# A change to a kernel

A Trainium2 kernel in raw Bass. Each change is traced through the code before it is run; then its result is given, and at the end why.

## The inputs

The reference program's inputs, by name, type and shape:

~~~text
x: float32 [3125, 128]
src: int32 [103125]
dst: int32 [103125]
edge_type_4: int32 [103125]
L0_gnn_layer_reg: float32 [10]
L1_gnn_W_msg: float32 [512, 128]
L1_gnn_b_msg: float32 [512]
L1_gnn_w_ih: float32 [384, 128]
L1_gnn_w_hh: float32 [384, 128]
L1_gnn_b_ih: float32 [384]
L1_gnn_b_hh: float32 [384]
~~~

## The kernel

This version passes the check below. Parts that the changes do not touch are left out, as marked.

~~~python
from contextlib import ExitStack
import numpy as np
import concourse.bass as bass
from concourse import mybir
DT = mybir.dt
F32, F16, F8, I32, U8 = DT.float32, DT.float16, DT.float8e4, DT.int32, DT.uint8
ALU = mybir.AluOpType
ACT = mybir.ActivationFunctionType
AX = mybir.AxisListType
ds = bass.ds
N = 3125
E = 103125
F = 128
TILES = 25
Q = N // TILES
CH = 125
NCH = E // CH
ROWS = 75
PER = NCH // ROWS
W = 8
QB = Q + 1
PAD = NCH + W + 7
CA = TILES * TILES
TYPES = 4
HOPS = 10
STEPS = 4
ALPHA = 0.1
EPS = 1e-5
ONE = 1024
UNIT = 512.0
BOUND = 11.4
MAGIC = 12582912.0
SIZES = [4, 4, 4, 4, 3, 3, 3]
START = [sum(SIZES[:k]) for k in range(7)]
BLOCKS = len(SIZES)
BLOCK_OF = [k for k, n in enumerate(SIZES) for _ in range(n)]
RING = 5
PS0 = 12
DIGITS = 5
LOADS = (TYPES + 1) * DIGITS
BIG = CA * 128
TILE_BYTES = TILES * 128
LO, MANY, LOWBITS = 0, QB, 0x03030303
class Chain:
    def __init__(self, eng, sem):
        self.eng, self.sem, self.base, self.k = eng, sem, 0, 0
    def __call__(self, ins):
        self.k += 1
        ins.then_inc(self.sem, 1)
        self.eng.wait_ge(self.sem, self.base + self.k)
    def loop(self, i, per):
        self.start, self.per = self.base + self.k, per
        self.base, self.k = self.start + i * per, 0
    def done(self, count):
        assert self.k == self.per, (self.k, self.per)
        self.base, self.k = self.start + count * self.per, 0
def build(nc, x, src, dst, edge_type, layer_reg, w_msg, b_msg, w_ih, w_hh, b_ih, b_hh, out):
    scr_mm = nc.dram_tensor("chunk_minmax", (2, NCH), F32).ap()
    scr_win = nc.dram_tensor("windows", (2, QB), I32).ap()
    packed_dram = nc.dram_tensor("packed_counts", (128, BIG), U8).ap()
    x2_dram = nc.dram_tensor("x_after_hops", (Q, TILES * F), F32).ap()
    digits_dram = nc.dram_tensor("digit_counts", (LOADS, 128, BIG), U8).ap()
    ctx = ExitStack()
    with ctx:
        def sb(name, shape, dt, where=None):
            return (where or ctx).enter_context(nc.sbuf_tensor(name, shape, dt))
        def sem(name):
            return ctx.enter_context(nc.semaphore(name))
# ... lines 69 to 103 left out
        windows = sb("windows_row", [1, 2 * QB], I32)
        flag = sb("flag", [1, 1], I32)
        scrap = sb("scrap", [128, 1], I32)
        ones16 = sb("ones16", [128, 128], F16)
# ... lines 108 to 126 left out
            gate_z = sb("gate_z", [128, 512], F32, b)
# ... lines 128 to 171 left out
        ps = ctx.enter_context(nc.psum_tensor("ps", [128, 8, 512], F32))
# ... lines 173 to 186 left out
        s_ps_free, s_flagq = sem("pair_free"), sem("excess_noted")
        s_built, s_flag, s_flagp, s_flagi = sem("counts_built"), sem("excess_reduced"), sem("excess_summed"), sem("flag_made")
        s_packed = sem("packed_stored")
        s_deg, s_degd = sem("degrees_summed"), sem("degrees_made")
# ... lines 191 to 200 left out
        s_ld, s_sacc, s_epi = sem("tile_loaded"), sem("tile_summed"), sem("tile_finished")
        s_ld_m, s_sacc_m, s_epi_m = sem("typed_tile_loaded"), sem("typed_tile_summed"), sem("embedding_tile_made")
        s_x2b, s_otr, s_res, s_out = sem("x2_back"), sem("embedding_back"), sem("result_made"), sem("out_stored")
        block = ctx.enter_context(nc.Block())
# ... lines 205 to 207 left out
        def _(sp):
# ... lines 209 to 220 left out
            for k in range(5):
                sp.dma_start(packed_dram[:, k * BIG // 5:(k + 1) * BIG // 5],
                             big2[:, k * BIG // 5:(k + 1) * BIG // 5]).then_inc(s_packed, 16)
            sp.wait_ge(s_flagi, 1)
            over_any = sp.value_load(flag[0:1, 0:1], min_val=0, max_val=1)
            sp.wait_ge(s_packed, 80)
            sp.dma_start(x_again[0:Q, :, :].rearrange("p c f -> p (c f)"), x_v).then_inc(s_xa, 16)
# ... lines 228 to 246 left out
        def _(pool):
# ... lines 248 to 268 left out
            def stage(n, q, b):
                lo = pool.value_load(windows[0:1, ds(q, 1)], min_val=0, max_val=NCH)
                pool.wait_ge(s_hot, W * n + W)
                pool.tensor_tensor(win[0:CH, b, 0, :], tab[0:CH, 0, ds(lo, W)], q_off[0:CH, ds(q, 1)].broadcast_to([CH, W]), ALU.subtract)
                pool.tensor_copy(win[0:CH, b, 1:3, :], tab[0:CH, 1:3, ds(lo, W)]).then_inc(s_wst, 1)
            with pool.Fori(0, QB // 2) as i:
                stage(2 * i, 2 * i, 0)
                stage(2 * i + 1, 2 * i + 1, 1)
            pool.wait_ge(s_flagi, 1)
            with pool.If(pool.value_load(flag[0:1, 0:1], min_val=0, max_val=1) > 0):
                with pool.Fori(0, LOADS) as load:
                    with pool.Fori(0, QB // 2) as i:
# ... lines 281 to 300 left out
        def _(act):
# ... lines 302 to 311 left out
            def root(n):
                act.wait_ge(s_sq, n)
                act.activation(rs[0:Q, 1, :], rs[0:Q, 0, :], ACT.Sqrt).then_inc(s_sqr, 1)
# ... lines 315 to 323 left out
            def summed(n, q):
                act.wait_ge(s_hot_used, W * n + 2 * W)
                act.reg_add(extras, extras, act.value_load(windows[0:1, ds(q + MANY, 1)], min_val=0, max_val=NCH))
                act.wait_ge(s_more_used, act.snap(extras))
                act.wait_ge(s_flagq, n + 1)
            def evacuate(q, b):
                summed(q, q)
                act.activation(big1[:, :].rearrange("p (n q) -> p n q", q=128)[:, :, ds(q, 1)].rearrange("p n q -> p (n q)"),
                               pairs[b], ACT.Copy, scale=1.0 / ONE)
                act.activation(junk[:, b, :], pairs[b], ACT.Relu, bias=neg_lim[:, 0:1],
                               accum_out=over[:, ds(q, 1)]).then_inc(s_flagq, 1)
            with act.Fori(0, QB // 2) as i:
                evacuate(2 * i, 0)
                evacuate(2 * i + 1, 1)
            act.wait_ge(s_flagi, 1)
            over_any = act.value_load(flag[0:1, 0:1], min_val=0, max_val=1)
            with act.If(over_any > 0):
                act.wait_ge(s_tables, 1)
# ... lines 342 to 353 left out
                               ps[:, k, 0:SIZES[k] * Q].rearrange("p (c q) -> p c q", q=Q), ACT.Relu).then_inc(s_emb, 1)
            def high(s):
                for a in range(TILES):
                    act.wait_ge(s_mfull, TILES * s + a + 2)
                    act.activation(m_parts[0:Q, a, 0, :], m_full[0:Q, a % 2, :], ACT.Copy).then_inc(s_hi, 1)
            def update(turn, n, bank):
                act.activation(r_t[:, bank, 0:n], ps[:, bank, 0:n], ACT.Copy, scale=mscale[:, 1:2]).then_inc(s_rt, 1)
                act.wait_ge(s_grz, turn + 1)
                act.activation(gate_r[:, 0:n], ps[:, 2, 0:n], ACT.Sigmoid, bias=bias_rz[:, 0:1]).then_inc(s_sig, 1)
                act.activation(gate_z[:, 0:n], ps[:, 3, 0:n], ACT.Sigmoid, bias=bias_rz[:, 1:2]).then_inc(s_sig, 1)
                act.wait_ge(s_ct, turn + 2)
                act.activation(cand[:, 0:n], cand_t[:, 0:n], ACT.Tanh, bias=bias_ih[:, 2:3]).then_inc(s_tanh, 1)
            with act.If(over_any > 0):
                with act.Fori(0, STEPS) as s:
                    high(s)
                    with act.Fori(0, TILES) as c:
                        act.wait_ge(s_sacc_m, TILES * s + c + 2)
                        update(TILES * s + c, Q, 0)
            with act.If(over_any < 1):
                with act.Fori(0, STEPS) as s:
                    high(s)
                    for k in range(BLOCKS):
                        act.wait_ge(s_slot_free, TYPES * (BLOCKS * s + k + 1) + 2)
                        update(BLOCKS * s + k, SIZES[k] * Q, k % 2)
        @block.tensor
        def _(pe):
            def wait_alone(sem, value):
                pe.wait_ge(sem, value)
                pe.ldweights(ones16[:, :], tile_position=(0, 0))
            pe.wait_ge(s_const, 2)
            pe.wait_ge(s_raw, 48)
            for t in range(10):
                last = pe.transpose(ps[:, 6 + t // 4 % 2, t % 4 * F:t % 4 * F + F] if t < 8 else
                                    ps[:, 5, (t - 8) * F:(t - 7) * F], w_raw[:, t, :], ident[:, :])
            last.then_inc(s_wtr, 1)
            for j in range(3):
                pe.wait_ge(s_key, j + 1)
                if j == 2:
                    pe.wait_ge(s_trc, 1)
                for k in range(PER):
                    col = k % 6 * ROWS
                    last = pe.transpose(ps[0:CH, j % 2 * 2 + k // 6, col:col + ROWS],
                                        edge_p[0:ROWS, j, k * CH:(k + 1) * CH], ident[0:ROWS, 0:ROWS])
                last.then_inc(s_tr, 1)
            pe.wait_ge(s_trc, 3)
            pe.wait_ge(s_win_in, 16)
            def count(n, q, b):
                first = ps[:, 2 * b, PS0:512]
                second = ps[:, 2 * b + 1, 0:CA - 512 + PS0]
                pe.wait_ge(s_ps_free, n + 1)
                pe.wait_ge(s_flagq, n + 1)
                for w in range(W):
                    pe.wait_ge(s_hot, W * n + w + 2 * W + 1)
                    pe.matmul(first, hot_place[0:CH, w, :], hot_pair[0:CH, w, 0:512 - PS0],
                              start=w == 0, stop=False, skip_group_check=True)
                    last = pe.matmul(second, hot_place[0:CH, w, :], hot_pair[0:CH, w, 512 - PS0:CA],
                                     start=w == 0, stop=w == W - 1, skip_group_check=True)
                    last.then_inc(s_hot_used, 1)
                many = pe.value_load(windows[0:1, ds(q + MANY, 1)], min_val=0, max_val=NCH)
                with pe.If(many > 0):
                    with pe.Fori(0, many):
                        pe.reg_add(extras, extras, 1)
                        pe.wait_ge(s_more, pe.snap(extras))
                        pe.matmul(first, hot_place[0:CH, W, :], hot_pair[0:CH, W, 0:512 - PS0],
                                  start=False, stop=False, skip_group_check=True)
                        pe.matmul(second, hot_place[0:CH, W, :], hot_pair[0:CH, W, 512 - PS0:CA],
                                  start=False, stop=False, skip_group_check=True).then_inc(s_more_used, 1)
            extras = pe.alloc_register("extras_seen")
            pe.reg_mov(extras, 0)
            pe.sem_inc(s_hot_used, W)
            with pe.Fori(0, QB // 2) as i:
                count(2 * i, 2 * i, 0)
                count(2 * i + 1, 2 * i + 1, 1)
            pe.wait_ge(s_flag, 1)
            pe.matmul(ps[0:1, 5, 32:33], over1[:, 0:1], onesf[:, 0:1], start=True, stop=True).then_inc(s_flagp, 1)
            pe.wait_ge(s_flagi, 1)
            over_any = pe.value_load(flag[0:1, 0:1], min_val=0, max_val=1)
            def tile_sum(turn, rhs, bank):
                pe.wait_ge(s_epi, turn + 1)
                wait_alone(s_ld, 16 * DIGITS * (turn + 1))
                for d in range(DIGITS):
                    for a in range(TILES):
                        last = pe.matmul(bank, tile_f8[0:Q, d, a, :], rhs(a), start=d == 0 and a == 0,
                                         stop=d == DIGITS - 1 and a == TILES - 1)
                last.then_inc(s_sacc, 1)
            with pe.If(over_any > 0):
                with pe.Fori(0, LOADS) as load:
                    with pe.Fori(0, QB // 2) as i:
                        for b in range(2):
                            count(QB * (load + 1) + 2 * i + b, 2 * i + b, b)
                pe.sem_inc(s_sacc, 1)
                pe.sem_inc(s_sacc_m, 1)
                with pe.Fori(0, TILES) as c:
                    tile_sum(c, lambda a: ones16[0:Q, 0:1], ps[:, 0, 0:1])
            with pe.If(over_any < 1):
                pe.wait_ge(s_built, 1)
                for c in range(TILES):
                    for a in range(TILES):
                        last = pe.matmul(ps[:, 6, c:c + 1], tot_f8[0:Q, c, a, :], ones16[0:Q, 0:1],
                                         start=a == 0, stop=a == TILES - 1, skip_group_check=True)
                last.then_inc(s_deg, 1)
            def both(parts, a):
                return parts[0:Q, a, :, :].rearrange("p h f -> p (h f)")
            with pe.If(over_any > 0):
                pe.wait_ge(s_parts, TILES)
                with pe.Fori(0, HOPS // 2) as i:
                    for par, parts in enumerate((parts0, parts1)):
                        with pe.Fori(0, TILES) as c:
                            tile_sum(TILES * (2 * i + par + 1) + c, lambda a: both(parts, a), ps[:, 0, 0:2 * F])
            ready = {0: TILES - 3, TILES - 3: TILES - 2, TILES - 2: TILES - 1, TILES - 1: TILES}
            with pe.If(over_any < 1):
                with pe.Fori(0, HOPS // 2) as i:
                    for n in range(2 * TILES):
                        par, c = divmod(n, TILES)
                        wait_alone(s_ring, 2 * TILES * i + n + 1)
                        for a in range(TILES):
                            if c == 0 and a in ready:
                                wait_alone(s_parts, 2 * TILES * i + par * TILES + ready[a])
                            last = pe.matmul(ps[:, n % RING, 0:2 * F], tot_f8[0:Q, c, a, :],
                                             both((parts0, parts1)[par], a), start=a == 0, stop=a == TILES - 1)
                        last.then_inc(s_acc, 1)
            for k in range(BLOCKS):
                pe.wait_ge(s_nrm, START[k] + SIZES[k])
                for j in range(SIZES[k]):
                    last = pe.transpose(ps[:, k, j * Q:(j + 1) * Q], normed[0:Q, START[k] + j, :], ident[0:Q, 0:Q])
                last.then_inc(s_ntr, 1)
            pe.wait_ge(s_emb, BLOCKS)
            def message(s, a):
                pe.wait_ge(s_mfull, TILES * s + max(a, 1))
                pe.matmul(ps[0:Q, 6 + a % 2, :], emb[:, a, :], wt_msg[:, :], start=True, stop=True).then_inc(s_m, 1)
            def gates(turn, n, bank, e):
                r = r_t[:, bank, 0:n]
                pe.wait_ge(s_rt, turn + 2)
                pe.wait_ge(s_sig, 2 * turn + 1)
                pe.wait_ge(s_ct, turn + 1)
                for j in range(2):
                    pe.matmul(ps[:, 2 + j, 0:n], wt_ih[:, j * F:(j + 1) * F], r, start=True, stop=False)
                    last = pe.matmul(ps[:, 2 + j, 0:n], wt_hh[:, j * F:(j + 1) * F], e, start=False, stop=True)
                last.then_inc(s_grz, 1)
                pe.matmul(ps[:, 4, 0:n], wt_ih[:, 2 * F:3 * F], r, start=True, stop=True)
                pe.matmul(ps[:, 5, 0:n], wt_hh[:, 2 * F:3 * F], e, start=True, stop=True).then_inc(s_gn, 1)
            with pe.If(over_any > 0):
                with pe.Fori(0, STEPS) as s:
                    pe.wait_ge(s_epi_m, TILES * s + 1)
                    for a in range(TILES):
                        message(s, a)
                    wait_alone(s_mp, TILES * s + TILES + 1)
                    with pe.Fori(0, TILES) as c:
                        turn = TILES * s + c
                        pe.wait_ge(s_rt, turn + 1)
                        wait_alone(s_ld_m, 16 * TYPES * DIGITS * (turn + 1))
                        for t in range(TYPES):
                            for d in range(DIGITS):
                                for a in range(TILES):
                                    for h in range(2):
                                        last = pe.matmul(ps[:, 0, 0:Q], m_parts[0:Q, a, h, t * F:(t + 1) * F],
                                                         tile_f8[0:Q, t * DIGITS + d, a, 0:Q],
                                                         start=t == 0 and d == 0 and a == 0 and h == 0,
                                                         stop=t == TYPES - 1 and d == DIGITS - 1 and a == TILES - 1 and h == 1)
                        last.then_inc(s_sacc_m, 1)
                        gates(turn, Q, 0, emb[:, ds(c, 1), :].rearrange("p c q -> p (c q)"))
                pe.wait_ge(s_epi_m, TILES * STEPS + 1)
            with pe.If(over_any < 1):
                with pe.Fori(0, STEPS) as s:
                    def message_when_ready(a):
                        pe.wait_ge(s_emb, BLOCKS * s + BLOCK_OF[a] + 1)
                        message(s, a)
                    def gather(k, ts, a):
                        for t in ts:
                            for h in range(2):
                                last = pe.matmul(ps[:, k % 2, 0:SIZES[k] * Q], m_parts[0:Q, a, h, t * F:(t + 1) * F],
                                                 slots_f8[0:Q, t % 2, 0:SIZES[k], a, 0:Q],
                                                 start=a == 0 and t == 0 and h == 0,
                                                 stop=a == TILES - 1 and t == TYPES - 1 and h == 1)
                            if a == TILES - 1:
                                last.then_inc(s_slot_free, 1)
                    def block_gates(k):
                        gates(BLOCKS * s + k, SIZES[k] * Q, k % 2, emb[:, START[k]:START[k] + SIZES[k], :])
                    for k in range(BLOCKS):
                        used = TYPES * (BLOCKS * s + k)
                        if k == 0:
                            message_when_ready(0)
                            message_when_ready(1)
                            pe.wait_ge(s_rt, BLOCKS * s + 1)
                            pe.wait_ge(s_slot, used + 2)
                            for a in range(TILES):
                                if a + 2 < TILES:
                                    message_when_ready(a + 2)
                                wait_alone(s_mp, TILES * s + a + 2)
                                gather(k, (0, 1), a)
                            rest = (2, 3)
                        else:
                            pe.wait_ge(s_rt, BLOCKS * s + k)
                            rest = (0, 1, 2, 3)
                        for t in rest:
                            wait_alone(s_slot, used + t + 1)
                            for a in range(TILES):
                                gather(k, (t,), a)
                            if t == 0:
                                block_gates(k - 1)
                    block_gates(BLOCKS - 1)
                pe.wait_ge(s_emb, BLOCKS * (STEPS + 1))
            for k in range(BLOCKS):
                for j in range(SIZES[k]):
                    last = pe.transpose(ps[0:Q, k, j * F:(j + 1) * F], emb[:, START[k] + j, :], ident[:, :])
                last.then_inc(s_otr, 1)
        @block.vector
        def _(dve):
            steps, steps_g = Chain(dve, s_dve), Chain(dve, s_dve_g)
            def step(ins):
                steps(ins)
            TS, STT, TT = dve.tensor_scalar, dve.scalar_tensor_tensor, dve.tensor_tensor
            def rsqrt(value, plus, to, n):
                TS(rs[0:Q, 0, :], value, plus, None, ALU.add).then_inc(s_sq, 1)
                dve.wait_ge(s_sqr, n)
                step(dve.reciprocal(rs[0:Q, 2, :], rs[0:Q, 1, :]))
                step(TT(rs[0:Q, 3, :], rs[0:Q, 2, :], rs[0:Q, 2, :], ALU.mult))
                step(TT(rs[0:Q, 3, :], rs[0:Q, 3, :], rs[0:Q, 0, :], ALU.mult))
                step(TS(rs[0:Q, 3, :], rs[0:Q, 3, :], -0.5, 1.5, ALU.mult, ALU.add))
                step(TT(to, rs[0:Q, 3, :], rs[0:Q, 2, :], ALU.mult))
            dve.memset(tab[:, 0, :], -1e6)
            step(dve.memset(tab[:, 1:3, :], 0.0))
            dve.wait_ge(s_edges, 48)
            for j in range(3):
                last = dve.tensor_copy(edge_f[0:ROWS, j, :], edge_i[0:ROWS, j, :])
            step(last)
            by_chunk = edge_f[0:ROWS, 0, :].rearrange("p (k e) -> p k e", k=PER)
            dve.tensor_reduce(mm[0:ROWS, 0, :], by_chunk, AX.X, ALU.min)
            dve.tensor_reduce(mm[0:ROWS, 1, :], by_chunk, AX.X, ALU.max).then_inc(s_mm, 1)
            target, source, kind = (edge_f[0:ROWS, j, :] for j in range(3))
            key, place, weight = (edge_p[0:ROWS, j, :] for j in range(3))
            tmp = edge_t[0:ROWS, :]
            step(TS(place, source, -float(TILES // 2), 1.0 / TILES, ALU.add, ALU.mult))
            step(TS(place, place, MAGIC, -MAGIC, ALU.add, ALU.add))
            step(STT(out=tmp, in0=place, scalar=-float(TILES), in1=source, op0=ALU.mult, op1=ALU.add))
            STT(out=key, in0=target, scalar=float(TILES), in1=tmp, op0=ALU.mult, op1=ALU.add).then_inc(s_key, 2)
            step(TS(weight, kind, 1.0, 3.0, ALU.is_ge, ALU.mult))
            for t in (2, 3):
                step(TS(tmp, kind, float(t), 3.0 * 4 ** (t - 1), ALU.is_ge, ALU.mult))
                step(TT(weight, weight, tmp, ALU.add))
            TS(weight, weight, ONE + 1.0, None, ALU.add).then_inc(s_key, 1)
            for j in range(3):
                dve.wait_ge(s_tr, j + 1)
                to = tab[0:CH, j, 0:NCH].rearrange("e (p k) -> e k p", k=PER)
                for half, (lo, hi) in enumerate(((0, 6), (6, PER))):
                    last = dve.tensor_copy(to[:, lo:hi, :], ps[0:CH, j % 2 * 2 + half, 0:(hi - lo) * ROWS]
                                           .rearrange("e (k p) -> e k p", p=ROWS))
                last.then_inc(s_trc, 1)
            dve.wait_ge(s_mm_in, 16)
            dve.wait_ge(s_const, 10)
            step(TS(q25[:, 1:2], q25[:, 0:1], float(TILES - 1), None, ALU.add))
            h0, h1 = hit[0:QB, 0, :], hit[0:QB, 1, :]
            step(TS(h0, mmb[0:QB, 0, :], q25[0:QB, 1:2], None, ALU.is_le))
            step(STT(out=h1, in0=mmb[0:QB, 1, :], scalar=q25[0:QB, 0:1], in1=h0, op0=ALU.is_ge, op1=ALU.mult))
            step(STT(out=h0, in0=chunk[0:QB, :], scalar=1.0, in1=h1, op0=ALU.add, op1=ALU.mult))
            step(dve.tensor_reduce(lohi[0:QB, 1:2], h0, AX.X, ALU.max))
            step(STT(out=h0, in0=h1, scalar=-4.0 * NCH, in1=chunk[0:QB, :], op0=ALU.mult, op1=ALU.add))
            step(dve.tensor_reduce(lohi[0:QB, 0:1], h0, AX.X, ALU.min))
            step(TS(lohi[0:QB, 0:1], lohi[0:QB, 0:1], 4.0 * NCH, NCH - 1.0, ALU.add, ALU.min))
            step(TS(lohi[0:QB, 0:1], lohi[0:QB, 0:1], 0.0, None, ALU.max))
            step(TT(lohi[0:QB, 2:3], lohi[0:QB, 1:2], lohi[0:QB, 0:1], ALU.subtract))
            step(TS(lohi[0:QB, 2:3], lohi[0:QB, 2:3], -float(W), 0.0, ALU.add, ALU.max))
            dve.tensor_copy(win_i[0:QB, 0:1], lohi[0:QB, 0:1])
            dve.tensor_copy(win_i[0:QB, 1:2], lohi[0:QB, 2:3]).then_inc(s_win, 1)
            dve.wait_ge(s_x, 16)
            for c in range(TILES):
                step(dve.bn_stats(stat6[0:Q, c % 2, :], x_raw[0:Q, c, :]))
                last = dve.bn_aggr(stats[0:Q, c, :], stat6[0:Q, c % 2, :])
            step(last)
            rsqrt(stats[0:Q, :, 1], EPS, dis[0:Q, :], 1)
            for c in range(TILES):
                last = TS(hd[0:Q, c, :], x_raw[0:Q, c, :], stats[0:Q, c, 0:1], dis[0:Q, c:c + 1], ALU.subtract, ALU.mult)
            step(last)
            step(TS(hd[0:Q, :, :], hd[0:Q, :, :], 0.0, None, ALU.max))
            dve.wait_ge(s_small, 80)
            step(dve.memset(reg[:, HOPS:HOPS + 1], 0.0))
            TS(keep[:, :], reg[:, :], -1.0, 1.0, ALU.mult, ALU.add)
            step(TS(anchor[:, :], reg[:, :], ALPHA, None, ALU.mult))
            def magnitude(ap, of, by):
                step(TS(ap, of, by, None, ALU.mult))
                step(STT(out=ap, in0=ap, scalar=-1.0, in1=ap, op0=ALU.mult, op1=ALU.max))
            magnitude(grow[:, 0, :], reg[:, 0:HOPS], 1.0 - ALPHA)
            magnitude(grow[:, 1, :], keep[:, 0:HOPS], 1.0)
            step(TT(grow[:, 0, :], grow[:, 0, :], grow[:, 1, :], ALU.add))
            magnitude(grow[:, 1, :], anchor[:, 0:HOPS], BOUND)
            step(dve.memset(bnd[:, 0:1], BOUND))
            for h in range(HOPS):
                step(STT(out=bnd[:, h + 1:h + 2], in0=bnd[:, h:h + 1], scalar=grow[:, 0, h:h + 1],
                         in1=grow[:, 1, h:h + 1], op0=ALU.mult, op1=ALU.add))
            def powers(value, exponent, power, inverse):
                step(TS(exponent, value.bitcast(I32), 23, None, ALU.logical_shift_right))
                step(TS(exponent, exponent, -1.0, 268.0, ALU.mult, ALU.add))
                step(TS(exponent, exponent, 1.0, 253.0, ALU.max, ALU.min))
                step(TS(power, exponent, 23, None, ALU.logical_shift_left))
                step(TS(exponent, exponent, -1.0, 254.0, ALU.mult, ALU.add))
                step(TS(inverse, exponent, 23, None, ALU.logical_shift_left))
            powers(bnd[:, :], expo[:, :], scale[:, :], unscale[:, :])
            step(TS(gain[:, :], reg[:, 0:HOPS], (1.0 - ALPHA) * UNIT, None, ALU.mult))
            step(TT(gain[:, :], gain[:, :], unscale[:, 0:HOPS].bitcast(F32), ALU.mult))
            dve.wait_ge(s_raw, 48)
            step(dve.tensor_reduce(mbound[:, 0:4], w_raw[:, 0:4, :], AX.X, ALU.add, apply_absolute_value=True))
            magnitude(bias_nat[:, :], bias_nat[:, :], 1.0)
            step(STT(out=mbound[:, 0:4], in0=mbound[:, 0:4], scalar=BOUND * 1.001, in1=bias_nat[:, :],
                     op0=ALU.mult, op1=ALU.add))
            dve.tensor_reduce(mbound[:, 5:6], mbound[:, 0:4], AX.X, ALU.max).then_inc(s_bnd, 1)
            dve.wait_ge(s_bndr, 1)
            powers(mbound[:, 6:7], mexp[:, 0:1], mscale[:, 0:1].bitcast(I32), mexp[:, 1:2])
            step(TS(mscale[:, 1:2], mexp[:, 1:2].bitcast(F32), UNIT, None, ALU.mult))
            dve.wait_ge(s_wtr, 1)
            TS(wt_msg[:, :], ps[:, 6, :], mscale[:, 0:1], None, ALU.mult)
            TS(bias_msg[:, :], bias_msg[:, :], mscale[:, 0:1], None, ALU.mult)
            dve.tensor_copy(wt_ih[:, :], ps[:, 7, 0:3 * F])
            dve.tensor_copy(wt_hh[:, 0:F], ps[:, 7, 3 * F:4 * F])
            dve.tensor_copy(wt_hh[:, F:3 * F], ps[:, 5, 0:2 * F])
            step(TT(bias_rz[:, :], bias_ih[:, 0:2], bias_hh[:, 0:2], ALU.add))
            for m in (big1, big2):
                last = dve.memset(m[:, :].bitcast(DT.uint16).rearrange("p (n q) -> p n q", q=64)[:, :, 63:64], 0)
            step(last)
            dve.sem_inc(s_prep, 1)
            dve.sem_inc(s_ps_free, 2)
            dve.sem_inc(s_hot, 2 * W)
            dve.wait_ge(s_win_in, 16)
            made = dve.alloc_register("extras_made")
            dve.reg_mov(made, 0)
            made_g = dve.alloc_register("extras_made_by_type")
            dve.reg_mov(made_g, 0)
            dve.sem_inc(s_more_used, 1)
            dve.sem_inc(s_mfull, 1)
            dve.sem_inc(s_mp, 1)
            dve.sem_inc(s_ct, 1)
            def onehots(n, q, b, m=None):
                many = dve.value_load(windows[0:1, ds(q + MANY, 1)], min_val=0, max_val=NCH)
                dve.wait_ge(s_wst, n + 1)
                if m is not None:
                    weights = win[0:CH, b, 2, :]
                    steps_g(TS(weights, weights, want[0:CH, ds(m, 1)], every[0:CH, ds(m, 1)], ALU.is_equal, ALU.max))
                for w in range(W):
                    dve.wait_ge(s_hot_used, W * n + w + 1)
                    TS(hot_place[0:CH, w, :], iota_place[0:CH, :], win[0:CH, b, 1, w:w + 1], None, ALU.is_equal)
                    TS(hot_pair[0:CH, w, :], iota_pair[0:CH, :], win[0:CH, b, 0, w:w + 1],
                       win[0:CH, b, 2, w:w + 1], ALU.is_equal, ALU.mult).then_inc(s_hot, 1)
                with dve.If(many > 0):
                    lo = dve.value_load(windows[0:1, ds(q, 1)], min_val=0, max_val=NCH - 1)
                    with dve.Fori(0, many) as j:
                        dve.reg_add(made, made, 1)
                        dve.wait_ge(s_more_used, dve.snap(made))
                        col = nc.s_assert_within(lo + j + W, 0, PAD - 1)
                        TS(win_x[0:CH, 0:1], tab[0:CH, 0, ds(col, 1)], q_off[0:CH, ds(q, 1)], None, ALU.subtract)
                        dve.tensor_copy(win_x[0:CH, 1:3], tab[0:CH, 1:3, ds(col, 1)].rearrange("p j o -> p (j o)"))\
                           .then_inc(s_xs, 1)
                        dve.wait_ge(s_xs, dve.snap(made))
                        if m is not None:
                            TS(win_x[0:CH, 2:3], win_x[0:CH, 2:3], want[0:CH, ds(m, 1)], every[0:CH, ds(m, 1)],
                               ALU.is_equal, ALU.max).then_inc(s_xs_g, 1)
                            dve.reg_add(made_g, made_g, 1)
                            dve.wait_ge(s_xs_g, dve.snap(made_g))
                        TS(hot_place[0:CH, W, :], iota_place[0:CH, :], win_x[0:CH, 1:2], None, ALU.is_equal)
                        TS(hot_pair[0:CH, W, :], iota_pair[0:CH, :], win_x[0:CH, 0:1], win_x[0:CH, 2:3],
                           ALU.is_equal, ALU.mult).then_inc(s_more, 1)
            def pack(q, b):
                dve.wait_ge(s_flagq, q + 3)
                by_q = [m[:, :].rearrange("p (n q) -> p n q", q=128)[:, :, ds(q, 1)].rearrange("p n q -> p (n q)")
                        for m in (big1, big2)]
                return STT(out=by_q[1], in0=by_q[0], scalar=-float(ONE), in1=pairs[b], op0=ALU.mult, op1=ALU.add)\
                    .then_inc(s_ps_free, 1)
            onehots(0, 0, 0)
            with dve.Fori(0, QB // 2 - 1) as i:
                onehots(2 * i + 1, 2 * i + 1, 1)
                pack(2 * i, 0)
                onehots(2 * i + 2, 2 * i + 2, 0)
                pack(2 * i + 1, 1)
            onehots(QB - 1, QB - 1, 1)
            pack(QB - 2, 0)
            pack(QB - 1, 1)
            dve.wait_ge(s_ps_free, QB + 2)
            dve.sem_inc(s_built, 1)
            dve.wait_ge(s_flagq, QB + 2)
            dve.tensor_reduce(over1[:, 0:1], over[:, :], AX.X, ALU.max).then_inc(s_flag, 1)
            dve.wait_ge(s_flagp, 1)
            TS(flag[0:1, 0:1], ps[0:1, 5, 32:33], 0.0, None, ALU.is_gt).then_inc(s_flagi, 1)
            dve.wait_ge(s_flagi, 1)
            over_any = dve.value_load(flag[0:1, 0:1], min_val=0, max_val=1)
            with dve.If(over_any > 0):
                dve.wait_ge(s_packed, 80)
                for m in range(TYPES + 1):
                    dve.memset(want[:, m:m + 1], ONE + 4.0 ** m)
                    dve.memset(every[:, m:m + 1], float(m == TYPES))
                for d in range(DIGITS):
                    last = dve.memset(mask[:, d:d + 1], 15 << 4 * d)
                steps_g(last)
                dve.sem_inc(s_tables, 1)
                dve.sem_inc(s_epi, 1)
                dve.sem_inc(s_epi_m, 1)
                def wait_carrier():
                    dve.memset(scrap[:, :], 0)
                def digit(n, q, b, d):
                    dve.wait_ge(s_flagq, n + 3)
                    steps_g(TS(cnt_m[:, :], cnt_i[:, b, :], mask[:, ds(d, 1)], None, ALU.bitwise_and))
                    wait_carrier()
                    steps_g(TS(cnt_8[:, :], cnt_m[:, :], 1.0 / UNIT, None, ALU.mult, saturate=False))
                    steps_g(dve.tensor_copy(big1[:, :].rearrange("p (n q) -> p n q", q=128)[:, :, ds(q, 1)]
                                            .rearrange("p n q -> p (n q)"), cnt_8[:, :].bitcast(U8)))
                    dve.sem_inc(s_ps_free, 1)
                wait_carrier()
                with dve.Fori(0, TYPES + 1) as m:
                    steps_g.loop(m, 8 * DIGITS * (QB // 2))
                    outer = steps_g.base
                    with dve.Fori(0, DIGITS) as d:
                        with dve.Fori(0, QB // 2) as i:
                            steps_g.base, steps_g.k = outer + 8 * (QB // 2) * d + 8 * i, 0
                            for b in range(2):
                                n = QB * (m * DIGITS + d + 1) + 2 * i + b
                                onehots(n, 2 * i + b, b, m)
                                digit(n, 2 * i + b, b, d)
                            assert steps_g.k == 8
                        dve.wait_ge(s_plane, 16 * (m * DIGITS + d + 1))
                    steps_g.k = steps_g.per
                steps_g.done(TYPES + 1)
                with dve.Fori(0, TILES) as c:
                    dve.wait_ge(s_sacc, c + 2)
                    steps_g.loop(c, 1)
                    steps_g(TS(deg[0:Q, ds(c, 1)], ps[0:Q, 0, 0:1], UNIT, 1.0, ALU.mult, ALU.max))
                    dve.sem_inc(s_epi, 1)
                steps_g.done(TILES)
            with dve.If(over_any < 1):
                dve.wait_ge(s_deg, 1)
                TS(deg[0:Q, :], ps[0:Q, 6, 0:TILES], UNIT, 1.0, ALU.mult, ALU.max).then_inc(s_degd, 1)
                dve.wait_ge(s_degd, 1)
            step(dve.reciprocal(inv_deg[0:Q, :], deg[0:Q, :]))
            rsqrt(deg[0:Q, :], 0.0, dis[0:Q, :], 2)
            step(TT(sqd[0:Q, :], deg[0:Q, :], dis[0:Q, :], ALU.mult))
            for c in range(TILES):
                last = TS(hd[0:Q, c, :], hd[0:Q, c, :], dis[0:Q, c:c + 1], None, ALU.mult)
            step(last)
            def split(step, value, c, parts, power, rest=None):
                at = parts[0:Q, c, :, :] if isinstance(c, int) else parts[0:Q, ds(c, 1), :, :].rearrange("p c h f -> p (c h) f")
                step(TS(at[:, 0, :], value, power, None, ALU.mult))
                if rest:
                    rest()
                return STT(out=at[:, 1, :], in0=value, scalar=power, in1=at[:, 0, :], op0=ALU.mult, op1=ALU.subtract)
            def tile_of(m, c):
                return m[0:Q, c, :] if isinstance(c, int) else m[0:Q, ds(c, 1), :].rearrange("p c f -> p (c f)")
            def column(m, c):
                return m[0:Q, c:c + 1] if isinstance(c, int) else m[0:Q, ds(c, 1)]
            def carry(step, value, c, h):
                step(TS(hop_tmp[0:Q, 2, :], value, keep[0:Q, ds(h, 1)], None, ALU.mult))
                step(STT(out=tile_of(g, c), in0=tile_of(hd, c), scalar=anchor[0:Q, ds(h, 1)], in1=hop_tmp[0:Q, 2, :],
                         op0=ALU.mult, op1=ALU.add))
            def hop_tile(step, bank, c, h, parts, read):
                power = scale[0:Q, ds(h + 1, 1)].bitcast(F32)
                new = hop_tmp[0:Q, 1, :]
                step(STT(out=hop_tmp[0:Q, 0, :], in0=bank[:, 0:F], scalar=column(coef, c),
                         in1=tile_of(g, c), op0=ALU.mult, op1=ALU.add))
                step(STT(out=new, in0=bank[:, F:2 * F], scalar=column(coef, c),
                         in1=hop_tmp[0:Q, 0, :], op0=ALU.mult, op1=ALU.add))
                read()
                return split(step, new, c, parts, power, lambda: carry(step, new, c, h + 1))
            dve.sem_inc(s_ring, RING)
            for c in range(TILES):
                split(step, hd[0:Q, c, :], c, parts0, scale[0:Q, 0:1].bitcast(F32)).then_inc(s_parts, 1)
            for c in range(TILES):
                carry(step, hd[0:Q, c, :], c, 0)
            dve.wait_ge(s_packed, 80)
            with dve.If(over_any > 0):
                with dve.Fori(0, HOPS // 2) as i:
                    steps_g.loop(i, 2 * (1 + 6 * TILES))
                    outer = steps_g.base
                    for par, parts in enumerate((parts1, parts0)):
                        steps_g.base, steps_g.k = outer + par * (1 + 6 * TILES), 0
                        steps_g(TS(coef[0:Q, :], inv_deg[0:Q, :], gain[0:Q, ds(2 * i + par, 1)], None, ALU.mult))
                        dve.memset(scrap[:, :], 0)
                        with dve.Fori(0, TILES) as c:
                            steps_g.base, steps_g.k = outer + par * (1 + 6 * TILES) + 1 + 6 * c, 0
                            dve.wait_ge(s_sacc, TILES * (2 * i + par + 1) + c + 2)
                            steps_g(hop_tile(steps_g, ps[0:Q, 0, :], c, 2 * i + par, parts, lambda: None))
                            dve.sem_inc(s_epi, 1)
                            assert steps_g.k == 6
                    steps_g.k = steps_g.per
                steps_g.done(HOPS // 2)
            with dve.If(over_any < 1):
                with dve.Fori(0, HOPS // 2) as i:
                    steps.loop(i, 2 * (1 + 5 * TILES))
                    for par, parts in enumerate((parts1, parts0)):
                        step(TS(coef[0:Q, :], inv_deg[0:Q, :], gain[0:Q, ds(2 * i + par, 1)], None, ALU.mult))
                        for c in range(TILES):
                            n = par * TILES + c
                            dve.wait_ge(s_acc, 2 * TILES * i + n + 1)
                            hop_tile(step, ps[0:Q, n % RING, :], c, 2 * i + par, parts,
                                     lambda: dve.sem_inc(s_ring, 1)).then_inc(s_parts, 1)
                steps.done(HOPS // 2)
            steps = Chain(dve, s_dve_late)
            dve.wait_ge(s_xa, 16)
            for c in range(TILES):
                last = STT(out=x2[0:Q, c, :], in0=g[0:Q, c, :], scalar=sqd[0:Q, c:c + 1], in1=x_again[0:Q, c, :],
                           op0=ALU.mult, op1=ALU.add)
            last.then_inc(s_x2, 1)
            dve.wait_ge(s_x2, 1)
            for c in range(TILES):
                step(dve.bn_stats(stat6[0:Q, c % 2, :], x2[0:Q, c, :]))
                last = dve.bn_aggr(stats[0:Q, c, :], stat6[0:Q, c % 2, :])
            step(last)
            rsqrt(stats[0:Q, :, 1], EPS, dis[0:Q, :], 3)
            for c in range(TILES):
                TS(normed[0:Q, c, :], x2[0:Q, c, :], stats[0:Q, c, 0:1], dis[0:Q, c:c + 1],
                   ALU.subtract, ALU.mult).then_inc(s_nrm, 1)
            dve.sem_inc(s_slot_free, 2)
            dve.wait_ge(s_x2_out, 16)
            def low(s, a):
                dve.wait_ge(s_hi, TILES * s + a + 1)
                TT(m_parts[0:Q, a, 1, :], m_full[0:Q, a % 2, :], m_parts[0:Q, a, 0, :], ALU.subtract).then_inc(s_mp, 1)
            def messages(s):
                for a in range(TILES):
                    dve.wait_ge(s_mp, TILES * s + max(a, 1))
                    dve.wait_ge(s_m, TILES * s + a + 1)
                    TT(m_full[0:Q, a % 2, :], ps[0:Q, 6 + a % 2, :], bias_msg[0:Q, :], ALU.add).then_inc(s_mfull, 1)
                    if a:
                        low(s, a - 1)
                low(s, TILES - 1)
            def update(step, turn, n, e, wide, meanwhile=None):
                dve.wait_ge(s_gn, turn + 1)
                dve.wait_ge(s_sig, 2 * turn + 2)
                step(STT(out=cand_h[:, 0:n], in0=ps[:, 5, 0:n], scalar=bias_hh[:, 2:3], in1=gate_r[:, 0:n],
                         op0=ALU.add, op1=ALU.mult))
                TT(cand_t[:, 0:n], ps[:, 4, 0:n], cand_h[:, 0:n], ALU.add).then_inc(s_ct, 1)
                if meanwhile:
                    meanwhile()
                dve.wait_ge(s_tanh, turn + 1)
                step(TT(wide(diff), e, wide(cand), ALU.subtract))
                dve.wait_ge(s_sig, 2 * turn + 3)
                step(TT(diff[:, 0:n], diff[:, 0:n], gate_z[:, 0:n], ALU.mult))
                step(TT(e, wide(cand), wide(diff), ALU.add))
            with dve.If(over_any > 0):
                steps_g.base, steps_g.k = steps_g.base + steps_g.k, 0
                start = steps_g.base
                with dve.Fori(0, STEPS) as s:
                    messages(s)
                    with dve.Fori(0, TILES) as c:
                        steps_g.base, steps_g.k = start + 4 * (TILES * s + c), 0
                        update(steps_g, TILES * s + c, Q, emb[:, ds(c, 1), :].rearrange("p c q -> p (c q)"),
                               lambda m: m[:, 0:Q])
                        assert steps_g.k == 4
                        dve.sem_inc(s_epi_m, 1)
            with dve.If(over_any < 1):
                for k in range(BLOCKS):
# ... lines 898 to 900 left out
                    def unpack(k, t):
                        u = TYPES * (BLOCKS * s + k) + t
                        words = SIZES[k] * TILE_BYTES // 4
                        dve.wait_ge(s_slot_free, u + 1)
                        TS(slots[:, t % 2, 0:words * 4].bitcast(I32),
                           big1[:, START[k] * TILE_BYTES:(START[k] + SIZES[k]) * TILE_BYTES].bitcast(I32),
                           2 * t, LOWBITS, ALU.logical_shift_right, ALU.bitwise_and).then_inc(s_slot, 1)
# ... lines 908 to 931 left out
_INS = ["x", "src", "dst", "edge_type_4", "L0_gnn_layer_reg", "L1_gnn_W_msg", "L1_gnn_b_msg",
        "L1_gnn_w_ih", "L1_gnn_w_hh", "L1_gnn_b_ih", "L1_gnn_b_hh"]
def kernel(**inputs):
# ... lines 935 to 940 left out
    for name in _INS:
        a = _np.ascontiguousarray(inputs[name])
        arrays[f"in_{name}"] = a
        args.append(nc.dram_tensor(f"in_{name}", a.shape, _mybir.dt.from_np(a.dtype), kind="ExternalInput").ap())
    out = nc.dram_tensor("out_0", (N, F), F32, kind="ExternalOutput").ap()
# ... lines 946 to 949 left out
~~~

## The check

Each version is built for the chip and then run in the instruction-level simulator with its race detector on. The run must end, and the outputs must be finite and agree with the reference within bounds. A version can fail by a data race, a semaphore race, a deadlock, NaN or inf, wrong values, a read of memory that it has not written, or a refusal by the build. The simulator fills memory that was never written with NaN and refuses most reads of bytes that still belong to an earlier tile.

## Change 1, to the kernel above

~~~diff
--- before.py
+++ after.py
@@ -730,7 +730,7 @@
             dve.wait_ge(s_flagq, QB + 2)
             dve.tensor_reduce(over1[:, 0:1], over[:, :], AX.X, ALU.max).then_inc(s_flag, 1)
             dve.wait_ge(s_flagp, 1)
-            TS(flag[0:1, 0:1], ps[0:1, 5, 32:33], 0.0, None, ALU.is_gt).then_inc(s_flagi, 1)
+            TS(flag[0:1, 0:1], ps[0:1, 5, 32:33], -1.0, None, ALU.is_gt).then_inc(s_flagi, 1)
             dve.wait_ge(s_flagi, 1)
             over_any = dve.value_load(flag[0:1, 0:1], min_val=0, max_val=1)
             with dve.If(over_any > 0):
~~~

### Trace

1. One hunk. `TS(flag[0:1, 0:1], ps[0:1, 5, 32:33], 0.0, None, ALU.is_gt)` gets threshold `-1.0`. It touches the int32 `flag` tile and the read of PSUM bank 5, column 32. The `s_flagi` increment, shapes and tiles are unchanged.

2. What value does `flag` take? ScalarE fills `over` with `ACT.Relu` and `accum_out`, so each entry is at least 0. `tensor_reduce` takes the max into `over1`, and `pe.matmul(ps[0:1, 5, 32:33], over1[:, 0:1], onesf[:, 0:1], ...)` sums it. The sum is at least 0, so `> -1.0` is always true and flag = 1, within `max_val=1`. An immediate of -1.0 is legal for VectorE.

3. Consequence: every engine loading `flag` takes `over_any > 0` and skips `over_any < 1`. Each load shown waits `s_flagi, 1`, so the engines agree. Does the general path stand alone?

4. Weights. `want` holds ONE + 4**m. The edge weight is ONE+1 plus 3, 12, 48 by kind, so 1, 4, 16, 64 over ONE: a match. For m = 4 `every` = 1 counts all edges. These sums are plain counts.

5. Digits. `15 << 4 * d` scaled by 1/512: d=0 gives up to 15/512, with a step of 1/512. Digit 4 could nominally reach 1920, but counts cannot exceed E = 103125, so digit 4 is at most 1 and gives 128. Results multiply by UNIT in `deg` and in `gain`, and `mscale[:, 1:2]` carries UNIT too. The values fit.

6. Count handshake, n = QB*(load+1)+2i+b. First trip n = 126: PE waits `s_ps_free` 127; the first pass left 2+126 = 128. `s_hot_used` for onehots is 8*126+w+1; PE's seed 8 plus 1008 gives 1016, so 1009 to 1016 are met. Pool's stage wait 8n+8 = 1016 against `s_hot` = 16+1008 = 1024 is met. Middle n = 128: `s_ps_free` 129 needs digit 126, which increments after its waited steps. Last n = 3275: `s_hot` reaches 16+8*3276 = 26224. No cycle appears. QB is even, so buffer parity continues.

7. `steps_g` accounting: onehots gives 1 and `digit` gives 3, times two = 8, as asserted. `per` = 8*5*63 = 2520, five trips 12600. Between planes, `dve.wait_ge(s_plane, 16 * (m * DIGITS + d + 1))` protects `big1`, ending at 400 for 25 planes.

8. Do tile sums hang? `s_epi` starts at 1 from VectorE and `s_sacc` at 1 from PE. Degree turn 0: PE waits `s_epi` 1, VectorE waits `s_sacc` 2. Turn 24 leaves `s_epi` 26, which hop turn 25 wants. The last turn, 274, wants 275 and has it. `hop_tile` makes 2+1+2 steps plus the returned one = 6, as asserted. `parts0` and `parts1` alternate, and the next hop's first wait covers the last tile of the previous one.

9. Typed steps. `s_ld_m` peaks at 16*20*100 = 32000 and `s_ld` at 80*275 = 22000. PE waits `s_rt` turn+1 before rewriting bank 0; `s_sig` 2*turn+1 and `s_ct` turn+1 free banks 2 to 5. VectorE's `update` has four steps, as asserted, then `s_epi_m` reaches 101, the final PE wait. Messages use banks 6 and 7 behind `s_mfull`, so the matmul into a bank follows its previous drain.

10. Is a skipped increment needed later? `s_degd` is waited only inside the skipped block, and `s_deg` likewise. `s_slot_free` and `s_ring` are only seeded. `s_x2`, `s_nrm`, `s_ntr` and `s_emb` come from common code. `inv_deg` reads `deg`, written in the general branch by waited steps.

11. PSUM bank 5 column 32 is read by VectorE after `s_flagp`, and PE then needs `s_flagi`. The Trainium skill's PSUM page says two engines must not touch one bank and quadrant together; these waits keep them apart.

12. Pool's digit stores and loads, its `q_off` use and ScalarE's general evacuation are partly left out. Run length grows about 25-fold in counting, which is a simulator burden rather than a wait cycle.

13. Forecast: the change forces a complete general path with the same mathematics. Riskiest is the repeated rewrite of `big1` while planes are stored, closed by the `s_plane` wait. A pass is expected, with residual risk in the hidden lines and the longer run.

Verdict before the run: it passes the check (chance of passing: 83 in 100).

### Result

The version failed with a data race.

~~~text
RaceCondition: Single-core race (core 0)
WRITE(gate_z) without proper synchronization with prior op READ(gate_z) which is DVE instruction #70444, but this WRITE is only synchronized with DVE instructions through #70442.
Prior Instruction I-10206 : DVE TensorTensor wait:S[rz_gates]>=R[DVE_tmp_10203] out=[dt.float32@diff_set:[[512, 128], [1, 125]]] in=[dt.float32@diff_set:[[512, 128], [1, 125]], dt.float32@gate_z_set:[[512, 128], [1, 125]]] op=AluOpType.mult  update:S[general_vector_steps]++1
Current Instruction I-785 : ACT Activation out=[dt.float32@gate_z_set:[[512, 128], [1, 125]]] in=[dt.float32@ps_set+1536:[[4096, 128], [1, 125]], dt.float32@bias_rz_set+1:[[2, 128], [1, 1]], 1, 0] func=ActivationFunctionType.Sigmoid  update:S[rz_gates]++1
~~~

## Trying a fix

The message sets ScalarE's Sigmoid write of `gate_z`, I-785, against VectorE's multiply, I-10206, #70444, which read it; ScalarE knows VectorE only through #70442. Width 125 means the general branch, which threshold `-1.0` always selects. In VectorE's `update`, #70442 is the `cand_t` add that increments `s_ct`; the subtract and the multiply follow. Next turn, PE's `gates` waits `s_ct, turn + 1`, then increments `s_grz`, on which ScalarE writes both gates. That covers `gate_r`, read before the add, not `gate_z`, read after it. The repair must put the last turn's multiply before this write. `s_epi_m`, seeded 1 and incremented after all four waited steps, does so; waiting in the general loop leaves the shared `update` alone, since the other branch never increments it.

~~~diff
--- before.py
+++ after.py
@@ -369,4 +369,5 @@
                     with act.Fori(0, TILES) as c:
                         act.wait_ge(s_sacc_m, TILES * s + c + 2)
+                        act.wait_ge(s_epi_m, TILES * s + c + 1)
                         update(TILES * s + c, Q, 0)
             with act.If(over_any < 1):
~~~

Before turn T, ScalarE now needs `s_epi_m` at T + 1: the seed plus T finished updates, so the earlier multiply is over. VectorE's next increment needs this turn's Tanh, so it follows the wait, and no cycle or uncounted racing increment appears. The other update buffers are already covered by `s_rt`, `s_ct`, `s_tanh` and `s_sig`. The remaining risk is a second fault in later steps or in left-out SP lines; a pass is likely. Chance of passing: 85 in 100.

The patched version passed the check.

The check reported no further fault in what was simulated; the patched version was not run on a chip. The patch cures the race in the general branch and keeps the threshold. The wait stands before all of `update`, so it also holds back the `r_t` copy and the `gate_r` Sigmoid, which did not need it: their overlap with the end of VectorE's previous turn is given up.

## Why change 1 failed

The rule, that a reader must be ordered before the overwrite, comes from the message; the Trainium skill's architecture page also calls unsynchronised access by independent engines a real hazard.

On a chip nothing orders the pair either, but 1000 PE matmuls (4×5×25×2) separate successive `gates`, so actual harm is unclear; not run. In the original kernel the same lines stood in a branch that `0.0` left unentered when no excess was found.

The trace in hindsight. Step 9 stopped short at "`s_sig` 2*turn+1 and `s_ct` turn+1 free banks 2 to 5". The claim holds for the PSUM banks, but the SBUF tiles of the turn, `gate_r`, `gate_z`, `cand` and `diff` among them, were never followed into the next turn. The printed `update` of both engines and `gates` were enough to show that `s_ct` does not mark the end of VectorE's turn.

Step 9 also noted that `s_epi_m` reaches 101 without asking who waits on it inside the `c` loop. In the failing version the printed PE code waits on it only for `TILES * s + 1` per step and 101 at the end, and the printed ScalarE code not at all; the patched version waits on it there.

Step 13 named the wrong risk in `big1`. The recounted numbers of steps 5 to 9 hold.

To carry over. When an edit makes a dormant branch run, trace each single-buffered SBUF tile from its last reader to the next turn's writer, and check that the waits in between rest on an increment that comes after that read has completed. An increment in the middle of the reader's turn, as on `s_ct`, covers only the reads completed before it: here `gate_r`, but not `gate_z`.
